# A change to a kernel

A Trainium2 kernel in raw Bass. Each change is traced through the code before it is run; then its result is given, and at the end why.

## The inputs

The reference program's inputs, by name, type and shape:

~~~text
L0_attn_X: float32 [8, 512, 128]
L0_attn_W_in: float32 [128, 4096]
L0_attn_b_in: float32 [4096]
L0_attn_W_out: float32 [1024, 128]
L0_attn_b_out: float32 [128]
L0_ffn_W1: float32 [8, 128, 512]
L0_ffn_b1: float32 [8, 512]
L0_ffn_W2: float32 [8, 512, 128]
L0_ffn_b2: float32 [8, 128]
L0_ffn_Wr: float32 [128, 8]
L0_ffn_br: float32 [8]
L1_attn_W_q: float32 [128, 128]
L1_attn_b_q: float32 [128]
L1_attn_W_k: float32 [128, 128]
L1_attn_b_k: float32 [128]
L1_attn_W_v: float32 [128, 128]
L1_attn_b_v: float32 [128]
L1_attn_W_o: float32 [128, 128]
L1_attn_b_o: float32 [128]
L1_ffn_w_router: float32 [128]
L1_ffn_w_block: float32 [128, 128]
~~~

## The kernel

This version passes the check below. Parts that the changes do not touch are left out, as marked.

~~~python
from contextlib import ExitStack
import numpy as np
import concourse.bass as bass
from concourse import mybir
ALU = mybir.AluOpType
ACT = mybir.ActivationFunctionType
AX = mybir.AxisListType
F32 = mybir.dt.float32
F32R = mybir.dt.float32r
P = 128
B, T, D = 8, 512, 128
NC = T // P
H0, E0 = 16, 64
PAIRS = H0 // 2
QUADS = H0 // 4
ATT_EPS = 1e-4
LN_EPS = 1e-5
NE, FF = 8, 512
NF = FF // P
TOP_K = 2
H1, E1 = 16, 8
LIN_EPS = 1e-6
KEEP = T * 3 // 4
NQ = B * QUADS
HR = 6
def build(nc, a, out):
    def scratch(name, shape):
        return nc.dram_tensor(name, shape, F32, kind="Internal").ap()
    x1 = scratch("x1", (B, P, NC, D))
    dsum = scratch("head_sums", (QUADS, 4, T))
    drec = scratch("head_recips", (QUADS, 2, 2, T))
    rwd = scratch("routing", (2, NE, T))
    with ExitStack() as ctx:
        def both(name, shape):
            return ctx.enter_context(nc.sbuf_tensor(name, shape, F32))
        ident = both("ident", [P, P])
        b1, b2 = both("b1", [P, NE * NF]), both("b2", [P, NE])
        wr, br, etri = both("wr", [P, NE]), both("br", [P, NE]), both("etri", [P, NE, NE])
        stats_f, mv_f = both("stats_f", [P, NC, 6]), both("mv_f", [P, NC, 2])
        std_f, rstd_f = both("std_f", [P, NC]), both("rstd_f", [P, NC])
        lg, pr = both("lg", [P, NC, NE]), both("pr", [P, NC, NE])
        m4, i4 = both("m4", [P, NC]), both("i4", [P, NC])
        gt, eq = both("gt", [P, NC, NE, NE]), both("eq", [P, NC, NE, NE])
        rank, rw = both("rank", [P, NC, NE]), both("rw", [P, NC, NE])
        holder = both("holder2", [P, 1])
        front = holder, b1, b2, wr, br, etri, stats_f, mv_f, std_f, rstd_f, lg, pr, m4, i4, gt, eq, rank, rw
        first = build_attention(nc, ctx, a, ident, x1, dsum, drec)
        build_rest(nc, ctx, a, ident, front, x1, rwd, out, first)
def product(nc, out, lhsT, rhs, start=True, stop=True):
    for i, (u, v) in enumerate(((0, 0), (1, 0), (0, 1))):
        m = nc.tensor.matmul(out, lhsT[u], rhs[v], start=start and i == 0, stop=stop and i == 2)
    return m
def fill(nc, bank, ident, n):
    for i in range(n):
        nc.tensor.matmul(bank[:, i % NC * P:(i % NC + 1) * P], ident[:, :], ident[:, :], start=True, stop=True)
def build_attention(nc, ctx, a, ident, x1, dsum, drec):
    with ExitStack() as own:
        def sb(name, shape, dt=F32):
            return own.enter_context(nc.sbuf_tensor(name, shape, dt))
        def psum(name, shape):
            return own.enter_context(nc.psum_tensor(name, shape, F32))
        def sem(name):
            return ctx.enter_context(nc.semaphore(name))
        wqkg = [sb("wqkg_h", [P, PAIRS, 3, P], F32R), sb("wqkg_l", [P, PAIRS, 3, P], F32R)]
        wv = [sb("wv_h", [P, H0 * E0], F32R), sb("wv_l", [P, H0 * E0], F32R)]
        bv = sb("bv", [P, H0 * E0])
        xs = [sb("xh", [P, 2, T], F32R), sb("xl", [P, 2, T], F32R)]
        xa = sb("xa", [P, NC, D])
        query = sb("query", [P, 3, T])
        key = sb("key", [P, 3, T])
        sqq = sb("sqq", [P, 2, T])
        sqk = sb("sqk", [P, 2, T])
        qrow = sb("qrow", [P, 2, T], F32R)
        krow = sb("krow", [P, 2, 2, T], F32R)
        high = sb("high", [P, T], F32R)
        head = sb("head", [P, 2, 32])
        row = sb("row", [P, 2, 4])
        row_one = sb("row_one", [P, 2, 2])
        row_any = sb("row_any", [P, 2, 2])
        both_one = sb("both_one", [P, 2])
        both_any = sb("both_any", [P, 2])
        row_low = sb("row_low", [P, 1])
        stats = sb("stats", [P, NC, 6])
        mv = sb("mv", [P, NC, 2])
        std = sb("std", [P, NC])
        rstd = sb("rstd", [P, NC])
        holder = sb("holder", [P, 1])
        w = sb("w", [P, 2, 4, NC, T])
        wout = sb("wout", [P, PAIRS, D])
        bqkg = sb("bqkg", [P, PAIRS, 3])
        bout = sb("bout", [P, 1])
        ones = sb("ones", [P, 32])
        gT = sb("gT", [P, PAIRS, T])
        hT = sb("hT", [P, 2, 2, T])
        vt = sb("vt", [P, NC, H0 * E0])
        wsum = sb("wsum", [P, 4, T])
        srow = sb("srow", [P, T])
        ssum = sb("ssum", [P, 4 * T // P])
        srec = sb("srec", [P, 4 * T // P])
        oT = sb("oT", [P, T])
        xc = sb("xc", [P, NC, D])
        sc = psum("sc", [P, 2, 2, T])
        pj = psum("pj", [P, 3, T])
        av = psum("av", [P, T])
        s_w_in = sem("s_w_in")
        s_rest_in = sem("s_rest_in")
        s_rest_h = sem("s_rest_h")
        s_rest_l = sem("s_rest_l")
        s_wv_in = sem("s_wv_in")
        s_in = sem("s_in")
        s_late_in = sem("s_late_in")
        s_ident = sem("s_ident")
        s_wsplit = sem("s_wsplit")
        s_ones = sem("s_ones")
        s_xa = sem("s_xa")
        s_stats = sem("s_stats")
        s_mv = sem("s_mv")
        s_std = sem("s_std")
        s_rstd = sem("s_rstd")
        s_xn = sem("s_xn")
        s_xs = sem("s_xs")
        s_pj = sem("s_pj")
        s_pj_free = sem("s_pj_free")
        s_sq = sem("s_sq")
        s_row = sem("s_row")
        s_high = sem("s_high")
        s_sc = sem("s_sc")
        s_d2 = sem("s_d2")
        s_sqrt = sem("s_sqrt")
        s_ln = sem("s_ln")
        s_w = sem("s_w")
        s_added = sem("s_added")
        s_av = sem("s_av")
        s_gated = sem("s_gated")
        s_sum_out = sem("s_sum_out")
        s_sum_in = sem("s_sum_in")
        s_rec = sem("s_rec")
        s_rec_out = sem("s_rec_out")
        s_bc = sem("s_bc")
        s_hT = sem("s_hT")
        s_xc = sem("s_xc")
        s_x1_out = sem("s_x1_out")
        N_LATE = 3
        PERIODS = range(-1, NQ + 3)
        SLOTS = 4
        Q0, K0, G0, Q1, K1, G1 = range(6)
        def bank_uses(j, k):
            names = []
            b, q = divmod(j, QUADS)
            if j + 1 < NQ:
                names += [("p", j + 1, i) for i in (((Q0, K0), (Q1, K1), (G0,), (G1,))[k])]
            if k == 0 and 0 <= j - 2 < NQ:
                names.append(("sum", j - 2))
            if k == 1 and q == 1 and b < B:
                names += [("v", b, n) for n in range(4, 8)]
            if k == 1 and 0 <= j - 3 < NQ:
                names.append(("out", j - 3))
            if k == 2 and q == 2 and b >= 1:
                names.append(("out_t", b - 1))
            if k == 2 and q == 2 and b + 1 < B:
                names += [("turn", b + 1, h) for h in range(2)]
            if k == 2 and j + 1 < NQ:
                names += [("q2", j + 1), ("k2", j + 1)]
            if k == 3 and q == 0 and b < B:
                names += [("v", b, n) for n in range(4)]
            return names
        use = {("turn", 0, 0): 0, ("turn", 0, 1): 1}
        for j in PERIODS:
            for k in range(SLOTS):
                for name in bank_uses(j, k):
                    use[name] = len(use)
        def weights_to_split():
            n, first = PAIRS * 3 * P, PAIRS * 3 * P // QUADS
            staged = w[:, 1].rearrange("p u c t -> p (u c t)")
            qkg = [m[:, :, :, :].rearrange("p g i e -> p (g i e)") for m in wqkg]
            return ((staged[:, 0:first], qkg[0][:, 0:first], qkg[1][:, 0:first]),
                    (staged[:, first:2 * first], qkg[0][:, first:2 * first], qkg[1][:, first:2 * first]),
                    (staged[:, n:n + H0 * E0], wv[0][:, :], wv[1][:, :]),
                    (staged[:, 2 * first:n], qkg[0][:, 2 * first:], qkg[1][:, 2 * first:]))
        def sync(sp):
            X = a["X"].rearrange("(b c p) d -> b p c d", c=NC, p=P)
            def load_x(tile, b, sem):
                sp.dma_start(tile[:, :, :], X[b]).then_inc(sem, 16)
            load_x(xa, 0, s_xa)
            sp.dma_start(ident[:, :], a["c_ident"]).then_inc(s_ident, 16)
            n = PAIRS * 3 * P
            staged = w[:, 1].rearrange("p u c t -> p (u c t)")
            W = a["W_qkg"].rearrange("p g i e -> p (g i e)")
            sp.dma_start(staged[:, 0:n // QUADS], W[:, 0:n // QUADS]).then_inc(s_w_in, 16)
            sp.dma_start(bqkg[:, :, :], a["b_qkg"]).then_inc(s_in, 16)
            sp.dma_start(staged[:, n // QUADS:n], W[:, n // QUADS:]).then_inc(s_rest_in, 16)
            sp.dma_start(staged[:, n:n + H0 * E0], a["W_v"]).then_inc(s_wv_in, 16)
            sp.dma_start(bv[:, :], a["b_v"].partition_broadcast(P)).then_inc(s_late_in, 16)
            sp.dma_start(wout[:, :, :], a["W_out"].rearrange("(g p) d -> p g d", p=P)).then_inc(s_late_in, 16)
            sp.dma_start(bout[:, :], a["b_out"].rearrange("(p o) -> p o", o=1)).then_inc(s_late_in, 16)
            load_x(xc, 0, s_xc)
            sp.wait_ge(s_pj, use["turn", 0, 1] + 1)
            load_x(xa, 1, s_xa)
            def normalizer(j):
                q = j % QUADS
                sp.wait_ge(s_pj_free, use["sum", j] + 1)
                sp.dma_start(dsum[q], srow[0:P:32, :]).then_inc(s_sum_out, 16)
                sp.wait_ge(s_sum_out, 16 * (j + 1))
                sp.dma_start(ssum[:, :], dsum[q].rearrange("u t -> (u t)").rearrange("(p k) -> p k", p=P)).then_inc(s_sum_in, 16)
                sp.wait_ge(s_rec, j + 1)
                sp.dma_start(drec[q].rearrange("r v t -> (r v t)").rearrange("(p k) -> p k", p=P), srec[:, :]).then_inc(s_rec_out, 16)
                sp.wait_ge(s_rec_out, 16 * (j + 1))
                for v in range(2):
                    sp.dma_start(hT[64 * v:64 * v + 64, j % 2, :, :],
                                 drec[q, :, v, :].partition_broadcast(64)).then_inc(s_bc, 16)
            def store_x1(b):
                sp.wait_ge(s_pj_free, use["out_t", b] + 1)
                sp.dma_start(x1[b], xc[:, :, :]).then_inc(s_x1_out, 16)
                sp.wait_ge(s_x1_out, 16 * (b + 1))
            for j in range(NQ - 3):
                normalizer(j)
                b, q = divmod(j, QUADS)
                if q == 0 and b >= 1:
                    store_x1(b - 1)
                    load_x(xc, b, s_xc)
                if q == 2 and b + 2 < B:
                    sp.wait_ge(s_pj, use["turn", b + 1, 1] + 1)
                    load_x(xa, b + 2, s_xa)
            return normalizer, store_x1
        def gpsimd(pool):
            nc.gpsimd.memset(ones[:, :], 1.0).then_inc(s_ones, 1)
            nc.gpsimd.memset(head[:, :, :], 0.0).then_inc(s_ones, 1)
            pool.wait_ge(s_ones, 2)
            for v in range(2):
                nc.gpsimd.memset(head[64 * v:64 * v + 64, v, :], 1.0).then_inc(s_ones, 1)
            source, hi, lo = weights_to_split()[0]
            pool.wait_ge(s_ones, 4)
            pool.wait_ge(s_wsplit, 1)
            nc.gpsimd.tensor_tensor(lo, source, hi.bitcast(F32), ALU.subtract).then_inc(s_wsplit, 1)
            def squares(j, r):
                g = 2 * j + r
                pool.wait_ge(s_pj_free, use["p", j, 3 * r] + 1)
                if j >= 1:
                    pool.wait_ge(s_pj, use["q2", j - 1] + 1)
                nc.gpsimd.tensor_tensor(sqq[:, r, :], query[:, g % 3, :], query[:, g % 3, :], ALU.mult).then_inc(s_sq, 1)
                pool.wait_ge(s_pj_free, use["p", j, 3 * r + 1] + 1)
                if j >= 1:
                    pool.wait_ge(s_pj, use["k2", j - 1] + 1)
                nc.gpsimd.tensor_tensor(sqk[:, r, :], key[:, g % 3, :], key[:, g % 3, :], ALU.mult).then_inc(s_sq, 1)
            def add_chunks(j, u):
                n = 3 * (4 * j + u)
                pool.wait_ge(s_w, 4 * j + u + 1)
                if j >= 1:
                    pool.wait_ge(s_pj, use["sum", j - 1] + 1)
                nc.gpsimd.tensor_tensor(wsum[:, u, :], w[:, j % 2, u, 0, :], w[:, j % 2, u, 1, :], ALU.add).then_inc(s_added, 1)
                for c in (2, 3):
                    pool.wait_ge(s_added, n + c - 1)
                    nc.gpsimd.tensor_tensor(wsum[:, u, :], wsum[:, u, :], w[:, j % 2, u, c, :], ALU.add).then_inc(s_added, 1)
            def normalize(j):
                q = j % QUADS
                pool.wait_ge(s_bc, 32 * (j + 1))
                pool.wait_ge(s_gated, 2 * (j + 1))
                nc.gpsimd.tensor_tensor(hT[:, j % 2, :, :], hT[:, j % 2, :, :],
                                        gT[:, 2 * q:2 * q + 2, :], ALU.mult).then_inc(s_hT, 1)
            for j in range(-1, NQ):
                if 0 <= j - 3 < NQ:
                    normalize(j - 3)
                if j + 1 < NQ:
                    squares(j + 1, 0)
                    squares(j + 1, 1)
                if j == -1:
                    for k, (source, hi, lo) in enumerate(weights_to_split()[1:]):
                        pool.wait_ge(s_rest_h, k + 1)
                        nc.gpsimd.tensor_tensor(lo, source, hi.bitcast(F32), ALU.subtract).then_inc(s_rest_l, 1)
                if 0 <= j - 1 < NQ:
                    for u in range(4):
                        add_chunks(j - 1, u)
            return normalize
        def tensor(pe):
            def bank(name):
                n = use[name]
                if n >= 3:
                    pe.wait_ge(s_pj_free, n - 2)
                return n % 3
            def turn(b):
                pe.wait_ge(s_xn, NC * (b + 1))
                for h in range(2):
                    n = bank(("turn", b, h))
                    for c in range(2 * h, 2 * h + 2):
                        m = nc.tensor.transpose(pj[:, n, c % 2 * P:(c % 2 + 1) * P], xa[:, c, :], ident[:, :])
                    m.then_inc(s_pj, 1)
            def values(b, n):
                c, h = divmod(n, 2)
                if n == 0 and b == 0:
                    pe.wait_ge(s_rest_l, 2)
                product(nc, pj[:, bank(("v", b, n)), :], [x[:, b % 2, c * P:(c + 1) * P] for x in xs],
                        [v[:, h * T:(h + 1) * T] for v in wv]).then_inc(s_pj, 1)
            def projection(j, i):
                b, q = divmod(j, QUADS)
                if q == 0 and i == Q0:
                    pe.wait_ge(s_pj_free, use["turn", b, 1] + 1)
                if i == Q0 and j in (1, 2):
                    pe.wait_ge(s_rest_l, 2 * j - 1)
                product(nc, pj[:, bank(("p", j, i)), :], [m[:, 2 * q + i // 3, i % 3, :] for m in wqkg],
                        [x[:, b % 2, :] for x in xs]).then_inc(s_pj, 1)
            def squared_lengths(j, name, squares):
                n = bank((name, j))
                pe.wait_ge(s_sq, 4 * j + 4)
                for u in range(4):
                    m = nc.tensor.matmul(pj[32 * u:32 * u + 32, n, :], head[:, u // 2, :], squares[:, u % 2, :],
                                         start=True, stop=True)
                m.then_inc(s_pj, 1)
            def distances(j, k):
                g = 2 * j + k // 2
                if k == 0:
                    pe.wait_ge(s_high, 4 * j + 3)
                if k == 2:
                    pe.wait_ge(s_pj_free, use["k2", j] + 1)
                halves = [slice(64 * v, 64 * v + 64) for v in range(2)]
                for i in range(2):
                    c = 2 * k % NC + i
                    if 8 * j + 2 * k >= 2:
                        pe.wait_ge(s_d2, 8 * j + 2 * k + i - 1)
                    for v in range(2):
                        nc.tensor.matmul(sc[:, i, v, :], krow[halves[v], j % 2, g % 2, c * P:(c + 1) * P],
                                         qrow[halves[v], j % 2, :], start=True, stop=False)
                for i in range(2):
                    c = 2 * k % NC + i
                    for v in range(2):
                        m = nc.tensor.matmul(sc[:, i, v, :], key[halves[v], g % 3, c * P:(c + 1) * P],
                                             query[halves[v], g % 3, :], start=False, stop=True)
                    m.then_inc(s_sc, 1)
            def weighted_values(j, r):
                g = 2 * (j % QUADS) + r
                pe.wait_ge(s_w, 4 * j + 2 * r + 2)
                if j % QUADS == 0 and r == 0:
                    pe.wait_ge(s_pj_free, use["v", j // QUADS, 7] + 1)
                if 2 * j + r >= 1:
                    pe.wait_ge(s_gated, 2 * j + r)
                for c in range(NC):
                    for v in range(2):
                        m = nc.tensor.matmul(av[64 * v:64 * v + 64, :], vt[:, c, (2 * g + v) * E0:(2 * g + v + 1) * E0],
                                             w[:, j % 2, 2 * r + v, c, :], start=(c == 0), stop=(c == NC - 1))
                m.then_inc(s_av, 1)
            def sums(j):
                n = bank(("sum", j))
                if j == NQ - 2:
                    fill(nc, pj[:, n, :], ident, 10)
                pe.wait_ge(s_added, 12 * (j + 1))
                for u in range(4):
                    m = nc.tensor.matmul(pj[32 * u:32 * u + 32, n, :], ones[:, :], wsum[:, u, :], start=True, stop=True)
                m.then_inc(s_pj, 1)
            def last_sums():
                n = bank(("sum", NQ - 1))
                pe.wait_ge(s_w, 4 * NQ)
                for c in range(NC):
                    for u in range(4):
                        m = nc.tensor.matmul(pj[32 * u:32 * u + 32, n, :], ones[:, :], w[:, (NQ - 1) % 2, u, c, :],
                                             start=(c == 0), stop=(c == NC - 1))
                m.then_inc(s_pj, 1)
            def output(j):
                n = bank(("out", j))
                if j == 0:
                    pe.wait_ge(s_late_in, 16 * N_LATE)
                if j == NQ - 3:
                    fill(nc, pj[:, n, :], ident, 4)
                pe.wait_ge(s_hT, j + 1)
                for r in range(2):
                    m = nc.tensor.matmul(pj[:, n, :], wout[:, 2 * (j % QUADS) + r, :], hT[:, j % 2, r, :],
                                         start=(r == 0), stop=(r == 1))
                m.then_inc(s_pj, 1)
            def turn_output(b):
                n = bank(("out_t", b))
                pe.wait_ge(s_pj_free, use["out", QUADS * b + QUADS - 1] + 1)
                for c in range(NC):
                    m = nc.tensor.transpose(pj[:, n, c * P:(c + 1) * P], oT[:, c * P:(c + 1) * P], ident[:, :])
                m.then_inc(s_pj, 1)
            def step(j, k):
                b, q = divmod(j, QUADS)
                if 0 <= j < NQ:
                    distances(j, k)
                if j + 1 < NQ:
                    for i in ((Q0, K0), (Q1, K1), (G0,), (G1,))[k]:
                        projection(j + 1, i)
                if k == 0 and 0 <= j - 2 < NQ:
                    sums(j - 2)
                if k == 1 and q == 1 and b < B:
                    for n in range(4, 8):
                        values(b, n)
                if k == 1 and 0 <= j - 3 < NQ:
                    output(j - 3)
                if k == 2 and 0 <= j - 1 < NQ:
                    weighted_values(j - 1, 0)
                if k == 2 and q == 2 and b >= 1:
                    turn_output(b - 1)
                if k == 2 and q == 2 and b + 1 < B:
                    turn(b + 1)
                if k == 2 and j + 1 < NQ:
                    squared_lengths(j + 1, "q2", sqq)
                    squared_lengths(j + 1, "k2", sqk)
                if k == 3 and 0 <= j - 1 < NQ:
                    weighted_values(j - 1, 1)
                if k == 3 and q == 0 and b < B:
                    for n in range(4):
                        values(b, n)
            pe.wait_ge(s_ident, 16)
            fill(nc, pj[:, use["turn", 0, 0], :], ident, 12)
            turn(0)
            fill(nc, pj[:, use["turn", 0, 1] + 1, :], ident, 5)
            pe.wait_ge(s_wsplit, 2)
            pe.wait_ge(s_ones, 4)
            for j in range(-1, NQ):
                for k in range(SLOTS):
                    step(j, k)
            return weighted_values, sums, last_sums, output, turn_output
        def vector(dve):
            def bank(name):
                n = use[name]
                dve.wait_ge(s_pj, n + 1)
                return n % 3
            def norm_stats(b):
                dve.wait_ge(s_xa, 16 * (b + 1))
                layernorm_stats(nc, dve, xa, 0, stats, mv, b, s_stats, s_mv, holder[:, :])
            def norm_apply(b):
                layernorm_apply(nc, dve, xa, 0, xa, mv, std[:, :], rstd[:, :], b, s_std, s_rstd, s_xn)
            def turned(b):
                for h in range(2):
                    n = bank(("turn", b, h))
                    half = slice(h * T // 2, (h + 1) * T // 2)
                    nc.vector.tensor_copy(xs[0][:, b % 2, half], pj[:, n, 0:T // 2]).then_inc(s_xs, 1)
                    dve.wait_ge(s_xs, 2 * b + h + 1)
                    nc.vector.tensor_tensor(xs[1][:, b % 2, half], pj[:, n, 0:T // 2], xs[0][:, b % 2, half].bitcast(F32),
                                            ALU.subtract).then_inc(s_pj_free, 1)
            def values(b, n):
                c, h = divmod(n, 2)
                if b == 0 and n == 0:
                    dve.wait_ge(s_late_in, 16 * N_LATE)
                cols = slice(h * T, (h + 1) * T)
                nc.vector.tensor_tensor(vt[:, c, cols], pj[:, bank(("v", b, n)), :], bv[:, cols], ALU.add).then_inc(s_pj_free, 1)
            def projection(j, i):
                q = j % QUADS
                r, part = divmod(i, 3)
                s = (2 * j + r) % 3
                source, bias = pj[:, bank(("p", j, i)), :], bqkg[:, 2 * q + r, part:part + 1]
                if part == 0:
                    nc.vector.tensor_scalar(query[:, s, :], source, bias, -2.0, ALU.add, ALU.mult).then_inc(s_pj_free, 1)
                elif part == 1:
                    nc.vector.tensor_scalar(key[:, s, :], source, bias, None, ALU.add).then_inc(s_pj_free, 1)
                else:
                    if j >= QUADS:
                        dve.wait_ge(s_hT, j - QUADS + 1)
                    nc.vector.tensor_scalar(gT[:, 2 * q + r, :], source, bias, None, ALU.add).then_inc(s_pj_free, 1)
            def row_factors():
                dve.wait_ge(s_ident, 16)
                nc.vector.tensor_reduce(row[:, :, :], ident[:, :].rearrange("p (v r k) -> p r k v", v=2, r=2)[:, :, 0:4, :],
                                        AX.X, ALU.add).then_inc(s_row, 1)
                dve.wait_ge(s_row, 1)
                nc.vector.tensor_tensor(row_one[:, :, :], row[:, :, 0:4:2], row[:, :, 1:4:2], ALU.subtract).then_inc(s_row, 1)
                nc.vector.tensor_tensor(row_any[:, :, :], row[:, :, 0:4:2], row[:, :, 1:4:2], ALU.add).then_inc(s_row, 1)
                nc.vector.tensor_tensor(row_low[:, :], row[:, 0, 1:2], row[:, 1, 1:2], ALU.add).then_inc(s_row, 1)
                dve.wait_ge(s_row, 4)
                nc.vector.tensor_tensor(both_one[:, :], row_one[:, 0, :], row_one[:, 1, :], ALU.add).then_inc(s_row, 1)
                nc.vector.tensor_tensor(both_any[:, :], row_any[:, 0, :], row_any[:, 1, :], ALU.add).then_inc(s_row, 1)
                nc.vector.tensor_scalar(row_low[:, :], row_low[:, :], 0.25, None, ALU.mult).then_inc(s_row, 1)
                dve.wait_ge(s_row, 7)
                nc.vector.tensor_scalar(both_any[:, :], both_any[:, :], 0.25, None, ALU.mult).then_inc(s_row, 1)
                dve.wait_ge(s_row, 8)
            def high_rows(source, factor, one):
                nc.vector.tensor_scalar(high[:, :], source, factor, one, ALU.mult, ALU.add).then_inc(s_high, 1)
            def query_rows(j):
                if j >= 1:
                    dve.wait_ge(s_pj_free, use["k2", j - 1] + 1)
                source = pj[:, bank(("q2", j)), :]
                high_rows(source, both_any[:, 0:1], both_one[:, 1:2])
                dve.wait_ge(s_high, 4 * j + 1)
                if j >= 2:
                    dve.wait_ge(s_sc, 8 * (j - 1))
                nc.vector.scalar_tensor_tensor(qrow[:, j % 2, :], source, row_low[:, 0:1], high[:, :].bitcast(F32),
                                               ALU.mult, ALU.subtract).then_inc(s_pj_free, 1)
            def key_rows(j):
                dve.wait_ge(s_pj_free, use["q2", j] + 1)
                source = pj[:, bank(("k2", j)), :]
                for r in range(2):
                    if r == 1:
                        dve.wait_ge(s_high, 4 * j + 3)
                    high_rows(source, row_any[:, r, 1:2], row_one[:, r, 0:1])
                    dve.wait_ge(s_high, 4 * j + 2 * r + 2)
                    nc.vector.scalar_tensor_tensor(krow[:, j % 2, r, :], source, row[:, r, 3:4], high[:, :].bitcast(F32),
                                                   ALU.mult, ALU.subtract).then_inc((s_high, s_pj_free)[r], 1)
            def distances(j, k):
                s, r = j % 2, k // 2
                if j >= 2:
                    dve.wait_ge(s_added, 12 * (j - 2) + 6 * r + 6)
                for i in range(2):
                    c = 2 * k % NC + i
                    dve.wait_ge(s_sc, 8 * j + 2 * k + i + 1)
                    nc.vector.tensor_scalar(w[:, s, 2 * r:2 * r + 2, c, :], sc[:, i, :, :], 0.0, None,
                                            ALU.max).then_inc(s_d2, 1)
            def weighted_values(j, r):
                g = 2 * (j % QUADS) + r
                dve.wait_ge(s_av, 2 * j + r + 1)
                dve.wait_ge(s_pj_free, use["p", j, 3 * r + 2] + 1)
                nc.vector.tensor_tensor(gT[:, g, :], av[:, :], gT[:, g, :], ALU.mult).then_inc(s_gated, 1)
            def sums(j):
                if j >= 1:
                    dve.wait_ge(s_sum_out, 16 * j)
                nc.vector.tensor_scalar(srow[:, :], pj[:, bank(("sum", j)), :], ATT_EPS, None, ALU.add).then_inc(s_pj_free, 1)
            def reciprocals(j):
                dve.wait_ge(s_sum_in, 16 * (j + 1))
                nc.vector.reciprocal(srec[:, :], ssum[:, :]).then_inc(s_rec, 1)
            def output(j):
                n = bank(("out", j))
                if j % QUADS == 0:
                    nc.vector.tensor_scalar(oT[:, :], pj[:, n, :], bout[:, 0:1], None, ALU.add).then_inc(s_pj_free, 1)
                else:
                    dve.wait_ge(s_pj_free, use["out", j - 1] + 1)
                    nc.vector.tensor_tensor(oT[:, :], oT[:, :], pj[:, n, :], ALU.add).then_inc(s_pj_free, 1)
            def add_output(b):
                n = bank(("out_t", b))
                dve.wait_ge(s_xc, 16 * (b + 1))
                nc.vector.tensor_tensor(xc[:, :, :], xc[:, :, :], pj[:, n, :].rearrange("p (c d) -> p c d", c=NC),
                                        ALU.add).then_inc(s_pj_free, 1)
            def step(j, k):
                b, q = divmod(j, QUADS)
                if 0 <= j < NQ:
                    distances(j, k)
                if k == 3 and j + 1 < NQ:
                    key_rows(j + 1)
                if j + 1 < NQ:
                    for i in ((Q0, K0), (Q1, K1), (G0,), (G1,))[k]:
                        projection(j + 1, i)
                if k == 0 and 0 <= j - 2 < NQ:
                    sums(j - 2)
                if k == 0 and q == 2 and b + 1 < B:
                    norm_apply(b + 1)
                if k == 1 and q == 1 and b < B:
                    for n in range(4, 8):
                        values(b, n)
                    if b + 1 < B:
                        norm_stats(b + 1)
                if k == 1 and 0 <= j - 3 < NQ:
                    output(j - 3)
                if k == 2 and 0 <= j - 1 < NQ:
                    weighted_values(j - 1, 0)
                if k == 2 and q == 2 and b >= 1:
                    add_output(b - 1)
                if k == 2 and 0 <= j - 2 < NQ:
                    reciprocals(j - 2)
                if k == 2 and q == 2 and b + 1 < B:
                    turned(b + 1)
                if k == 2 and j + 1 < NQ:
                    query_rows(j + 1)
                if k == 3 and 0 <= j - 1 < NQ:
                    weighted_values(j - 1, 1)
                if k == 3 and q == 0 and b < B:
                    for n in range(4):
                        values(b, n)
            norm_stats(0)
            norm_apply(0)
            turned(0)
            row_factors()
            dve.wait_ge(s_in, 16)
            for j in range(-1, NQ - 1):
                for k in range(SLOTS):
                    step(j, k)
            return step, weighted_values, sums, reciprocals, output, add_output
        def scalar(act):
            def square_roots(j):
                for u in range(4):
                    r, v = divmod(u, 2)
                    act.wait_ge(s_d2, 8 * j + 4 * r + 4)
                    nc.scalar.activation(w[:, j % 2, u, :, :], w[:, j % 2, u, :, :], ACT.Sqrt).then_inc(s_sqrt, 1)
            def logarithm(j, u):
                act.wait_ge(s_sqrt, j * 4 + u + 1)
                nc.scalar.activation(w[:, j % 2, u, :, :], w[:, j % 2, u, :, :], ACT.Ln, bias=ATT_EPS).then_inc(s_ln, 1)
            def power(j, u):
                act.wait_ge(s_ln, j * 4 + u + 1)
                nc.scalar.activation(w[:, j % 2, u, :, :], w[:, j % 2, u, :, :], ACT.Exp, scale=-2.0).then_inc(s_w, 1)
            def weights(j):
                b, q = divmod(j, QUADS)
                square_roots(j)
                if q == 1 and b + 1 < B:
                    root(nc, act, std[:, :], mv, b + 1, s_mv, s_std)
                nc.scalar.preload_act_table_set("natural_log_exp_and_others")
                logarithm(j, 0)
                for u in range(4):
                    if u < 3:
                        logarithm(j, u + 1)
                    power(j, u)
            root(nc, act, std[:, :], mv, 0, s_mv, s_std)
            (first, first_hi, _), (second, second_hi, _), (values, values_hi, _), (rest, rest_hi, _) = weights_to_split()
            act.wait_ge(s_w_in, 16)
            nc.scalar.copy(first_hi, first).then_inc(s_wsplit, 1)
            act.wait_ge(s_rest_in, 16)
            nc.scalar.copy(second_hi, second).then_inc(s_rest_h, 1)
            act.wait_ge(s_wv_in, 16)
            nc.scalar.copy(values_hi, values).then_inc(s_rest_h, 1)
            nc.scalar.copy(rest_hi, rest).then_inc(s_rest_h, 1)
            for j in range(NQ - 1):
                weights(j)
            return square_roots, logarithm, power
        signals = {"use": use, "pj": s_pj, "pj_free": s_pj_free, "d2": s_d2, "added": s_added, "gated": s_gated, "x1_out": s_x1_out}
        return sync, gpsimd, tensor, vector, scalar, signals
def layernorm_stats(nc, dve, x, b, stats, mv, n, s_stats, s_mv, holder):
    nc.vector.memset(holder, 0.0)
    for c in range(NC):
        nc.vector.bn_stats(stats[:, c, :], chunk(x, b, c)).then_inc(s_stats, 1)
    dve.wait_ge(s_stats, NC * (n + 1))
    nc.vector.memset(holder, 0.0)
    for c in range(NC):
        nc.vector.bn_aggr(mv[:, c, :], stats[:, c, :]).then_inc(s_mv, 1)
def layernorm_apply(nc, dve, x, b, xn, mv, std, rstd, n, s_std, s_rstd, s_xn):
    dve.wait_ge(s_std, n + 1)
    nc.vector.reciprocal(rstd, std).then_inc(s_rstd, 1)
    dve.wait_ge(s_rstd, n + 1)
    for c in range(NC):
        nc.vector.tensor_scalar(xn[:, c, :], chunk(x, b, c), mv[:, c, 0:1], rstd[:, c:c + 1],
                                ALU.subtract, ALU.mult).then_inc(s_xn, 1)
def root(nc, act, std, mv, n, s_mv, s_std):
    act.wait_ge(s_mv, NC * (n + 1))
    nc.scalar.activation(std, mv[:, :, 1], ACT.Sqrt, bias=LN_EPS).then_inc(s_std, 1)
def chunk(x, b, c):
    return x[:, bass.ds(b * NC + c, 1), :].rearrange("p o d -> p (o d)")
def build_rest(nc, ctx, a, ident, front, x1, rwd, out, first):
    att_sync, att_gpsimd, att_tensor, att_vector, att_scalar, att = first
    use = att["use"]
    holder, b1, b2, wr, br, etri, stats_f, mv_f, std_f, rstd_f, lg, pr, m4, i4, gt, eq, rank, rw = front
    with ExitStack() as own:
        def sb(name, shape, dt=F32):
            return own.enter_context(nc.sbuf_tensor(name, shape, dt))
        def psum(name, shape):
            return own.enter_context(nc.psum_tensor(name, shape, F32))
        w1 = sb("w1", [P, NE, FF])
        w2 = sb("w2", [P, NE * NF, D])
        hr = sb("hr", [P, HR, T])
        x_first = sb("x_first", [P, NC, D])
        rwT = sb("rwT", [NE, T])
        w1s = [sb("w1_h", [P, NE, FF], F32R), sb("w1_l", [P, NE, FF], F32R)]
        xs = [sb("xs_h", [P, 2, T], F32R), sb("xs_l", [P, 2, T], F32R)]
        xn_f = sb("xn_f", [P, NC, D])
        xT_f = sb("xT_f", [P, T])
        ye = sb("ye", [P, T])
        rb0 = sb("rb0", [P, NE, T])
        yT = sb("yT", [P, T])
        x = sb("x", [P, B * NC, D])
        rb1 = sb("rb1", [P, NE, T])
        rb = [rb0, rb1]
        wq = sb("wq", [P, D])
        bq = sb("bq", [P, 1])
        wkv = sb("wkv", [P, 2 * D])
        bkv = sb("bkv", [P, 2 * D])
        wo = sb("wo", [P, D])
        bo = sb("bo", [P, D])
        wrt = sb("wrt", [P, D])
        wblk = sb("wblk", [P, D])
        dec = sb("dec", [P, NC])
        hmask = sb("hmask", [P, D + H1])
        ttri = sb("ttri", [P, (2 * NC - 1) * P])
        stats_t = sb("stats_t", [P, NC, 6])
        mv_t = sb("mv_t", [P, NC, 2])
        std_t = sb("std_t", [P, NC])
        rstd_t = sb("rstd_t", [P, NC])
        xn_t = sb("xn_t", [P, NC, D])
        xT_t = sb("xT_t", [P, T])
        qT = sb("qT", [P, T])
        kv = sb("kv", [P, NC, 2 * D + 1])
        kvm = sb("kvm", [P, D + H1])
        den = sb("den", [P, NC, H1])
        rden = sb("rden", [P, NC, H1])
        o1 = sb("o1", [P, NC, D])
        o1T = sb("o1T", [P, T])
        prod = sb("prod", [P, NC, D])
        score = sb("score", [P, NC])
        scr = w1[:, :, :].rearrange("p (i c) t -> p i c t", i=2)
        above = sb("above", [P, 2, NC])
        keep = sb("keep", [P, 2, NC])
        w2s = [sb("w2_h", [P, NE * NF // 2, D], F32R), sb("w2_l", [P, NE * NF // 2, D], F32R)]
# ... lines 673 to 683 left out
        S = {n: ctx.enter_context(nc.semaphore("r_" + n)) for n in names}
        in_w1 = [ctx.enter_context(nc.semaphore(f"s_in_w1_{e}")) for e in range(NE)]
        in_w2 = [ctx.enter_context(nc.semaphore(f"s_in_w2_{e}")) for e in range(NE)]
        NU = NE * NF
        AHEAD = 6
# ... lines 689 to 699 left out
        N_F = 13
        N_T, N_R = 11, 4
        LATE = B - 2
        def spare(i):
            return rb0[:, i, :].rearrange("p (c d) -> p c d", c=NC)
        def xn_of(t):
            return spare(2) if t == B - 1 else xn_t[:, :, :]
        def gel_of(t):
            return spare(0) if t == LATE else o1[:, :, :]
        def res_of(t):
            return spare(1) if t == LATE else prod[:, :, :]
        def score_row(t):
            return z[:, 0, :] if t == LATE else tb[:, 1, :]
        def block_bank(t):
            return z[:, 1, :] if t == LATE else tb[:, 0, :]
        def over(t, n):
            t = t[tuple(slice(None) for _ in t.shape)]
            return t.unsqueeze(len(t.shape)).to_broadcast(list(t.shape) + [n])
        def every(t, n):
            t = t[tuple(slice(None) for _ in t.shape)]
            return t.unsqueeze(1).to_broadcast([t.shape[0], n] + list(t.shape[1:]))
        def in_parts(n):
            return n >= NU and n % 2 == 1
        nat = "p (c d) -> p c d"
        def front_bank(f):
            return y[:, 1, :] if f == 0 else fa[:, :]
# ... lines 726 to 729 left out
            def load_experts(es):
                for e in es:
                    sp.dma_start(w1[:, e, :], a["W1"][e]).then_inc(in_w1[e], 16)
                    sp.dma_start(w2[:, e * NF:(e + 1) * NF, :], a["W2"][e].rearrange("(k p) d -> p k d", p=P)).then_inc(in_w2[e], 16)
# ... lines 734 to 741 left out
            def store(t):
                sp.wait_ge(S["res"], t + 1)
                sp.dma_start(out[t].rearrange("(c p) d -> p c d", p=P), res_of(t)).then_inc(S["out_dma"], 16)
# ... lines 745 to 785 left out
            def root_f(f):
                root(nc, act, std_f[:, :], mv_f, f, S["mv_f"], S["std_f"])
            def turned_f(f):
                act.wait_ge(S["turn_f"], f + 1)
                nc.scalar.copy(xT_f[:, :], front_bank(f)).then_inc(S["xT_f"], 1)
            def exponential(f):
                act.wait_ge(S["chain_f"], N_F * f + 3)
                nc.scalar.activation(pr[:, :, :], lg[:, :, :], ACT.Exp).then_inc(S["exp"], 1)
            def turned_routing(f):
                act.wait_ge(S["rwT_ps"], f + 1)
                if f >= 1:
                    act.wait_ge(S["rwd"], 16 * f)
                nc.scalar.copy(rwT[:, :], front_bank(f)[0:NE, :]).then_inc(S["rwT"], 1)
            def root_t(t, n):
                root(nc, act, std_t[:, :], mv_t, 2 * t + n, S["mv_t"], S["std_t"])
            def turned_t(t, n):
                act.wait_ge(S["turn_t"], 2 * t + n + 1)
                nc.scalar.copy(xT_t[:, :], ta[:, :]).then_inc(S["xT_t"], 1)
            def relu_q(t):
                act.wait_ge(S["qT_ps"], t + 1)
                nc.scalar.activation(qT[:, :], ta[:, :], ACT.Relu, bias=bq[:, 0:1]).then_inc(S["qT"], 1)
            def turned_o1(t):
                act.wait_ge(S["o1T_ps"], t + 1)
                nc.scalar.copy(o1T[:, :], ta[:, :]).then_inc(S["o1T"], 1)
            def gelu(t):
                act.wait_ge(S["blk"], t + 1)
                if t == LATE:
                    act.wait_ge(S["ye"], NE * (t + 1))
                nc.scalar.activation(gel_of(t), block_bank(t).rearrange(nat, c=NC), ACT.Gelu_apprx_tanh).then_inc(S["gel"], 1)
# ... lines 815 to 878 left out
        def _(pe):
# ... lines 880 to 890 left out
            def logits(f):
                pe.wait_ge(S["xT_f"], f + 1)
                for c in range(NC):
                    m = nc.tensor.matmul(front_bank(f)[:, c * NE:(c + 1) * NE], xT_f[:, c * P:(c + 1) * P], wr[:, :],
                                         start=(c == 0), stop=True, skip_group_check=True)
                m.then_inc(S["logits"], 1)
            def turn_routing(f):
                pe.wait_ge(S["rw"], f + 1)
                for c in range(NC):
                    m = nc.tensor.transpose(front_bank(f)[0:NE, c * P:(c + 1) * P], rw[:, c, :], ident[:, :])
                m.then_inc(S["rwT_ps"], 1)
            def turn_sum(t):
                pe.wait_ge(S["ya"], (NE - 1) * (t + 1))
                pe.wait_ge(S["rwT"], min(t + 2, B))
                for c in range(NC):
                    m = nc.tensor.transpose(fa[:, c * P:(c + 1) * P], yT[:, c * P:(c + 1) * P], ident[:, :])
                m.then_inc(S["yT_ps"], 1)
            def turn_t(t, n):
                pe.wait_ge(S["xn_t"], NC * (2 * t + n + 1))
                for c in range(NC):
                    m = nc.tensor.transpose(ta[:, c * P:(c + 1) * P], xn_of(t)[:, c, :], ident[:, :])
                m.then_inc(S["turn_t"], 1)
# ... lines 913 to 921 left out
            def keys_values(t):
                pe.wait_ge(S["kv"], t + 1)
                pe.wait_ge(S["qT"], t + 1)
                for c in range(NC):
                    m = nc.tensor.matmul(ta[:, 0:D + 1], kv[:, c, 0:D], kv[:, c, D:2 * D + 1], start=(c == 0), stop=(c == NC - 1))
                m.then_inc(S["kvm_ps"], 1)
            def numerators(t):
                pe.wait_ge(S["kvm"], t + 1)
                for c in range(NC):
                    m = nc.tensor.matmul(tb[:, c // 2, (c % 2) * 2 * D:(c % 2) * 2 * D + D + H1], qT[:, c * P:(c + 1) * P],
                                         kvm[:, :], start=(c % 2 == 0), stop=True, skip_group_check=True)
                m.then_inc(S["nd_ps"], 1)
            def turn_o1(t):
                pe.wait_ge(S["o1"], t + 1)
                for c in range(NC):
                    m = nc.tensor.transpose(ta[:, c * P:(c + 1) * P], o1[:, c, :], ident[:, :])
                m.then_inc(S["o1T_ps"], 1)
            def linear_output(t):
                pe.wait_ge(S["o1T"], t + 1)
                for c in range(NC):
                    m = nc.tensor.matmul(tb[:, 0, c * P:(c + 1) * P], o1T[:, c * P:(c + 1) * P], wo[:, :],
                                         start=(c == 0), stop=True, skip_group_check=True)
                m.then_inc(S["y1_ps"], 1)
# ... lines 945 to 951 left out
            def processed(t):
                pe.wait_ge(S["xT_t"], 2 * t + 2)
                for c in range(NC):
                    m = nc.tensor.matmul(block_bank(t)[:, c * P:(c + 1) * P], xT_t[:, c * P:(c + 1) * P], wblk[:, :],
                                         start=(c == 0), stop=True, skip_group_check=True)
                m.then_inc(S["blk"], 1)
# ... lines 958 to 986 left out
            def idle(t, n):
                if t == B - 1:
                    pe.wait_ge(S["ye"], NE * B - 1)
                    fill(nc, y[:, 0, :], ident, n)
            def step(b, k):
# ... lines 992 to 1039 left out
                if (b, k) == (0, 7):
                    output(NQ - 2)
                if (b, k) == (0, 16):
                    output(NQ - 1)
                if (b, k) == (0, 18):
                    turn_output(B - 1)
                if b < B:
                    n = b * NU + k
                    expert(n)
                    if n + AHEAD < B * NU:
                        hidden(n + AHEAD)
            weighted_values, sums, last_sums, output, turn_output = att_tensor(pe)
            sums(NQ - 2)
            output(NQ - 3)
            turn_f(0)
            fill(nc, z[:, 0, :], ident, 3)
# ... lines 1056 to 1066 left out
        def _(dve):
            V = nc.vector
            place = {}
            def link(chain, ins):
                place[chain] = place.get(chain, 0) + 1
                ins.then_inc(S[chain], 1)
                dve.wait_ge(S[chain], place[chain])
# ... lines 1074 to 1080 left out
            def front_norm(f):
                source, i = (x, f) if f else (x_first, 0)
                layernorm_apply(nc, dve, source, i, xn_f, mv_f, std_f[:, :], rstd_f[:, :], f, S["std_f"], S["rstd_f"], S["xn_f"])
            def lf(f, ins):
                link("chain_f", ins)
            def lt(t, ins):
                link("chain_t", ins)
            def lr(t, ins):
                link("chain_l" if t == LATE else "chain_t", ins)
            def softmax_start(f):
                dve.wait_ge(S["logits"], f + 1)
                lf(f, V.tensor_tensor(lg[:, :, :], front_bank(f)[:, 0:NC * NE].rearrange("p (c e) -> p c e", c=NC),
                                      every(br, NC), ALU.add))
                lf(f, V.tensor_reduce(m4[:, :], lg[:, :, :], AX.X, ALU.max))
                lf(f, V.tensor_tensor(lg[:, :, :], lg[:, :, :], over(m4, NE), ALU.subtract))
            def softmax_end(f):
                dve.wait_ge(S["exp"], f + 1)
                lf(f, V.tensor_reduce(m4[:, :], pr[:, :, :], AX.X, ALU.add))
                lf(f, V.reciprocal(i4[:, :], m4[:, :]))
                lf(f, V.tensor_tensor(pr[:, :, :], pr[:, :, :], over(i4, NE), ALU.mult))
# ... lines 1101 to 1107 left out
            def routing(f):
                lf(f, V.tensor_reduce(rank[:, :, :], gt[:, :, :, :], AX.X, ALU.add))
                lf(f, V.scalar_tensor_tensor(rw[:, :, :], rank[:, :, :], float(TOP_K), pr[:, :, :], ALU.is_lt, ALU.mult))
                lf(f, V.tensor_reduce(m4[:, :], rw[:, :, :], AX.X, ALU.add))
                lf(f, V.reciprocal(i4[:, :], m4[:, :]))
                V.tensor_tensor(rw[:, :, :], rw[:, :, :], over(i4, NE), ALU.mult).then_inc(S["rw"], 1)
            def hand_over(f):
                dve.wait_ge(S["xT_f"], f + 1)
                V.tensor_copy(xs[0][:, f % 2, :], xT_f[:, :]).then_inc(S["xs"], 1)
                dve.wait_ge(S["xs"], 2 * f + 1)
                V.tensor_tensor(xs[1][:, f % 2, :], xT_f[:, :], xs[0][:, f % 2, :].bitcast(F32), ALU.subtract).then_inc(S["xs"], 1)
            def add_experts(t):
                dve.wait_ge(S["yT_ps"], t + 1)
                xc = x[:, t * NC:(t + 1) * NC, :]
                lt(t, V.tensor_tensor(xc, xc, fa[:, :].rearrange(nat, c=NC), ALU.add))
            def tail_stats(t, n):
                layernorm_stats(nc, dve, x, t, stats_t, mv_t, 2 * t + n, S["stats_t"], S["mv_t"], holder[:, :])
            def tail_norm(t, n):
                layernorm_apply(nc, dve, x, t, xn_of(t), mv_t, std_t[:, :], rstd_t[:, :], 2 * t + n,
                                S["std_t"], S["rstd_t"], S["xn_t"])
            def add_kv_bias(t):
                dve.wait_ge(S["kv_ps"], t + 1)
                lt(t, V.tensor_tensor(kv[:, :, 0:2 * D], tb[:, :, :].rearrange("p g (c d) -> p (g c) d", c=2),
                                      every(bkv, NC), ALU.add))
            def decayed_keys(t):
                V.scalar_tensor_tensor(kv[:, :, 0:D], kv[:, :, 0:D], 0.0, over(dec, D), ALU.max, ALU.mult).then_inc(S["kv"], 1)
            def mask_heads(t):
                dve.wait_ge(S["kvm_ps"], t + 1)
                V.tensor_tensor(kvm[:, 0:D], ta[:, 0:D], hmask[:, 0:D], ALU.mult)
                V.tensor_scalar(kvm[:, D:D + H1], hmask[:, D:D + H1], ta[:, D:D + 1], None, ALU.mult).then_inc(S["kvm"], 1)
            nd = tb[:, :, :].rearrange("p g (c d) -> p (g c) d", c=2)
            def denominators(t):
                dve.wait_ge(S["nd_ps"], t + 1)
                if t == 0:
                    dve.wait_ge(S["eps_dec"], 2)
                lt(t, V.tensor_tensor(den[:, :, :], nd[:, :, D:D + H1], over(eps_dec, H1), ALU.add))
                lt(t, V.reciprocal(rden[:, :, :], den[:, :, :]))
            def divide(t):
                V.tensor_tensor(o1[:, :, :].rearrange("p c (h e) -> p c h e", e=E1),
                                nd[:, :, 0:D].rearrange("p c (h e) -> p c h e", e=E1), over(rden, E1), ALU.mult).then_inc(S["o1"], 1)
            def add_bias(t):
                xc = x[:, t * NC:(t + 1) * NC, :]
                lt(t, V.tensor_tensor(xc, xc, every(bo, NC), ALU.add))
            def add_linear(t):
                xc = x[:, t * NC:(t + 1) * NC, :]
                dve.wait_ge(S["y1_ps"], t + 1)
                lt(t, V.tensor_tensor(xc, xc, tb[:, 0, :].rearrange(nat, c=NC), ALU.add))
# ... lines 1155 to 1168 left out
            def kept(t):
                lr(t, V.tensor_tensor(above[:, 0, :], above[:, 0, :], above[:, 1, :], ALU.add))
                V.tensor_scalar(keep[:, 0, :], above[:, 0, :], float(KEEP), None, ALU.is_lt)
                lr(t, V.tensor_scalar(keep[:, 1, :], above[:, 0, :], float(KEEP), None, ALU.is_ge))
            def result_others(t):
                for c in range(NC):
                    ins = V.scalar_tensor_tensor(res_of(t)[:, c, :], xn_of(t)[:, c, :], keep[:, 1, c:c + 1], chunk(x, t, c), ALU.mult, ALU.add)
                lr(t, ins)
            def result_kept(t):
                dve.wait_ge(S["gel"], t + 1)
                for c in range(NC):
                    ins = V.scalar_tensor_tensor(res_of(t)[:, c, :], gel_of(t)[:, c, :], keep[:, 0, c:c + 1], res_of(t)[:, c, :], ALU.mult, ALU.add)
                ins.then_inc(S["res"], 1)
            def split_w1(e):
                dve.wait_ge(in_w1[e], 16)
                V.tensor_copy(w1s[0][:, e, :], w1[:, e, :]).then_inc(S["w1s"], 1)
                dve.wait_ge(S["w1s"], 2 * e + 1)
                V.tensor_tensor(w1s[1][:, e, :], w1[:, e, :], w1s[0][:, e, :].bitcast(F32), ALU.subtract).then_inc(S["w1s"], 1)
# ... lines 1187 to 1204 left out
            def add_weighed(g):
                b, e = g // NE, g % NE
                if e:
                    dve.wait_ge(S["ye"], g + 1)
                    V.tensor_tensor(yT[:, :], yT[:, :], ye[:, :], ALU.add).then_inc(S["ya"], 1)
            def step(b, k):
# ... lines 1211 to 1280 left out
                if (b, k) == (0, 8):
                    output(NQ - 2)
                    dve.wait_ge(S["in_b2"], 16)
                if (b, k) == (0, 12):
                    reciprocals(NQ - 1)
                if (b, k) == (0, 20):
                    output(NQ - 1)
                if (b, k) == (0, 21):
                    add_output(B - 1)
                if b == 0 and k >= 24:
# ... lines 1291 to 1293 left out
                    split_w2(k - 24)
            att_step, weighted_values, sums, reciprocals, output, add_output = att_vector(dve)
            att_step(NQ - 1, 0)
            dve.wait_ge(S["in_x"], 16)
# ... lines 1298 to 1302 left out
            sums(NQ - 2)
            output(NQ - 3)
            dve.wait_ge(S["turn_f"], 1)
            V.tensor_copy(xT_f[:, :], front_bank(0)).then_inc(S["xT_f"], 1)
# ... lines 1307 to 1336 left out
def kernel(**inputs):
# ... lines 1338 to 1360 left out
    a = {k: nc.dram_tensor(f"in_{k}", v.shape, F32, kind="ExternalInput").ap() for k, v in arrays.items()}
    out = nc.dram_tensor("out", (B, T, D), F32, kind="ExternalOutput").ap()
# ... lines 1363 to 1366 left out
~~~

## The check

Each version is built for the chip and then run in the instruction-level simulator with its race detector on. The run must end, and the outputs must be finite and agree with the reference within bounds. A version can fail by a data race, a semaphore race, a deadlock, NaN or inf, wrong values, a read of memory that it has not written, or a refusal by the build. The simulator fills memory that was never written with NaN and refuses most reads of bytes that still belong to an earlier tile.

## Change 1, to the kernel above

~~~diff
--- before.py
+++ after.py
@@ -144,17 +144,18 @@
         PERIODS = range(-1, NQ + 3)
         SLOTS = 4
         Q0, K0, G0, Q1, K1, G1 = range(6)
+        BY_SLOT = (Q0, K0, G0), (Q1, K1, G1), (), ()
         def bank_uses(j, k):
             names = []
             b, q = divmod(j, QUADS)
-            if j + 1 < NQ:
-                names += [("p", j + 1, i) for i in (((Q0, K0), (Q1, K1), (G0,), (G1,))[k])]
             if k == 0 and 0 <= j - 2 < NQ:
                 names.append(("sum", j - 2))
+            if k == 1 and 0 <= j - 3 < NQ:
+                names.append(("out", j - 3))
+            if j + 1 < NQ:
+                names += [("p", j + 1, i) for i in BY_SLOT[k]]
             if k == 1 and q == 1 and b < B:
                 names += [("v", b, n) for n in range(4, 8)]
-            if k == 1 and 0 <= j - 3 < NQ:
-                names.append(("out", j - 3))
             if k == 2 and q == 2 and b >= 1:
                 names.append(("out_t", b - 1))
             if k == 2 and q == 2 and b + 1 < B:
@@ -374,16 +375,16 @@
                 b, q = divmod(j, QUADS)
                 if 0 <= j < NQ:
                     distances(j, k)
-                if j + 1 < NQ:
-                    for i in ((Q0, K0), (Q1, K1), (G0,), (G1,))[k]:
-                        projection(j + 1, i)
                 if k == 0 and 0 <= j - 2 < NQ:
                     sums(j - 2)
+                if k == 1 and 0 <= j - 3 < NQ:
+                    output(j - 3)
+                if j + 1 < NQ:
+                    for i in BY_SLOT[k]:
+                        projection(j + 1, i)
                 if k == 1 and q == 1 and b < B:
                     for n in range(4, 8):
                         values(b, n)
-                if k == 1 and 0 <= j - 3 < NQ:
-                    output(j - 3)
                 if k == 2 and 0 <= j - 1 < NQ:
                     weighted_values(j - 1, 0)
                 if k == 2 and q == 2 and b >= 1:
@@ -521,11 +522,13 @@
                     distances(j, k)
                 if k == 3 and j + 1 < NQ:
                     key_rows(j + 1)
-                if j + 1 < NQ:
-                    for i in ((Q0, K0), (Q1, K1), (G0,), (G1,))[k]:
-                        projection(j + 1, i)
                 if k == 0 and 0 <= j - 2 < NQ:
                     sums(j - 2)
+                if k == 1 and 0 <= j - 3 < NQ:
+                    output(j - 3)
+                if j + 1 < NQ:
+                    for i in BY_SLOT[k]:
+                        projection(j + 1, i)
                 if k == 0 and q == 2 and b + 1 < B:
                     norm_apply(b + 1)
                 if k == 1 and q == 1 and b < B:
@@ -533,8 +536,6 @@
                         values(b, n)
                     if b + 1 < B:
                         norm_stats(b + 1)
-                if k == 1 and 0 <= j - 3 < NQ:
-                    output(j - 3)
                 if k == 2 and 0 <= j - 1 < NQ:
                     weighted_values(j - 1, 0)
                 if k == 2 and q == 2 and b >= 1:
~~~

### Trace

1. The hunks in order.
   - New tuple `BY_SLOT = (Q0, K0, G0), (Q1, K1, G1), (), ()`. It is a local of `build_attention`, placed after `Q0..G1` exist and seen by its closures.
   - `bank_uses`: `sum` and `out` come before the projections. G0 moves from slot 2 to 0 and G1 from 3 to 1. This touches the `use` numbers and hence the pj bank `n % 3` and the s_pj/s_pj_free targets.
   - `tensor` `step`: the same order of `sums`, `output`, projections. The old `output` place goes.
   - `vector` `step`: the same order, in two hunks.
   No shape, buffer or semaphore is added.

2. Do the three orders agree? A mismatch would break `use`.
   - k=0: sum, Q0, K0, G0 in all three; `norm_apply` uses no pj.
   - k=1: out, Q1, K1, G1, v4..v7 in all three.
   - k=2: out_t, turn 0, turn 1, q2, k2. PE issues that order. Vector does `add_output`, `turned`, `query_rows`, and takes k2 through `key_rows` first in slot 3.
   - k=3: only v0..v3, after k2.
   Each use has one s_pj and one s_pj_free increment (key_rows only at r=1), so the counts follow the indices.

3. First trip, j=-1, where `divmod` gives q=3. The turns are 0 and 1. Then Q0=2, K0=3, G0=4, Q1=5, K1=6, G1=7, q2=8, k2=9. The second startup `fill` uses index 2, bank 2, as does Q0 next on the same engine. `pe.wait_ge(s_pj_free, n - 2)` makes K0 wait for 1 and G0 for 2, both from `turned(0)`. q2 (8) waits for 6, so Q1 is freed. k2 (9) waits for 7, K1. Vector needs nothing later from PE to free those.

4. Middle trip, j=6: can G0 in slot 0 block Vector? `projection(7, G0)` waits `s_hT >= 4`, which is `normalize(3)`. Pool runs it first in iteration 6, before `squares(7, ...)`. It waits `s_bc >= 128` and `s_gated >= 8`. The former needs `sums(3)` and `reciprocals(3)`, Vector step 5 slots 0 and 2. The latter is weighted_values(3), step 4. Sync sits before them at worst in `load_x`: after normalizer(2) it waits turn(1), step 2. Pool's iteration 5 ends with `add_chunks(4)`, needing s_w from step 4's distances and sum(3) on PE at step 5. Nothing depends on step 6, so no cycle forms.

5. Does that wait still protect gT? G0 of j=7 writes column 2*3+0=6, last used by j=3. `normalize(3)` reads it, and `s_hT >= 4` follows that read. The reader of the new value, `weighted_values(7, 0)`, waits `use["p", 7, 2] + 1`, now simply reached sooner. Ordered both ways.

6. Earlier `sums(j-2)` on PE: at step 6, `s_added >= 60` means add_chunks(4), Pool iteration 5, after squares(6). Those squares need Q and K of step 5 only. ACT's weights(4) has q=0; for q=1 (j=5) its `root` needs norm_stats from step 5 slot 1, before step 7 wants it. Vector `sums(4)` waits `s_sum_out >= 64`, normalizer(3), available as in step 4. srow stays guarded.

7. Earlier `output(j-3)`: PE waits `s_hT`, which does not need Q1 or K1 of this step. In slot 2 `turn_output` waits for out(4b-1) freed; Vector does that in slot 1 of the same step without needing PE's slot 2. hT reuse: output(j-2) is taken by Vector at step j+1, before `reciprocals(j)` at step j+2, which gates the overwriting broadcast.

8. query/key reuse: Q1(j+1) writes slot (2j+3)%3, held by group 2j. PE reads group 2j in distances(j,0) and (j,1), both issued before Q1, and the Trainium skill's TensorE page has matmuls complete in program order, so s_pj from Q1 covers them. Q0(j+1) replaces group 2j-1, last read in step j-1.

9. Weight splits: Q0 is still first for each j, so `if i == Q0 and j in (1, 2)` precedes K0, G0 and the rest. Values keep `s_rest_l >= 2`.

10. Slot 3 with q=0: v0 waits for G1, v1 for q2, v2 for k2. `key_rows` frees k2 after `distances(j, 3)` on Vector, whose PE half precedes values. No cycle. Vector's new neighbours (among them distances then sums, sums then Q0, output then Q1, G1 then values) share no destination; oT keeps its `use["out", j - 1] + 1` wait.

11. Last trips: j=30 has the final projections. From j=31 the uses are sums, outs and out_t only, and the total before is unchanged, so tail indices and banks equal the old ones. Parts of `build_rest`'s `step` and setup are left out; printed calls keep sums(30), output(29), output(30), output(31), turn_output(7).

12. Weighing: no fault was met. The riskiest new access is the early gT write in slot 0, closed by `dve.wait_ge(s_hT, j - QUADS + 1)`, whose producers all lie in earlier steps. The forecast is a pass.

Verdict before the run: it passes the check (chance of passing: 95 in 100).

### Result

The version passed the check. It also gave the right result on a Trainium2 chip.

## Why change 1 passed

A near version failed with a data race:

~~~text
RaceCondition: Single-core race (core 0)
WRITE(query) without proper synchronization with prior op READ(query) which is PE instruction #71, but this WRITE is only synchronized with PE instructions through #64.
Prior Instruction I-3793 :  PE Matmult out=[dt.float32@sc_set+1024:[[2048, 128], [1, 512]]] in=[dt.float32@query_set:[[1536, 64], [1, 512]], dt.float32@key_set+384:[[1536, 64], [1, 128]]] start_tensor_calc=False stop_tensor_calc=True tile_size=(64, 128) tile_position=(0, 0) 
[cut]
~~~

From that version to this one:

~~~diff
--- before.py
+++ after.py
@@ -145,14 +145,14 @@
         SLOTS = 4
         Q0, K0, G0, Q1, K1, G1 = range(6)
-        BY_SLOT = (Q0, K0, Q1), (K1, G0, G1), (), ()
+        BY_SLOT = (Q0, K0, G0), (Q1, K1, G1), (), ()
         def bank_uses(j, k):
             names = []
             b, q = divmod(j, QUADS)
+            if k == 0 and 0 <= j - 2 < NQ:
+                names.append(("sum", j - 2))
             if k == 1 and 0 <= j - 3 < NQ:
                 names.append(("out", j - 3))
             if j + 1 < NQ:
                 names += [("p", j + 1, i) for i in BY_SLOT[k]]
-            if k == 0 and 0 <= j - 2 < NQ:
-                names.append(("sum", j - 2))
             if k == 1 and q == 1 and b < B:
                 names += [("v", b, n) for n in range(4, 8)]
@@ -376,4 +376,6 @@
                 if 0 <= j < NQ:
                     distances(j, k)
+                if k == 0 and 0 <= j - 2 < NQ:
+                    sums(j - 2)
                 if k == 1 and 0 <= j - 3 < NQ:
                     output(j - 3)
@@ -381,6 +383,4 @@
                     for i in BY_SLOT[k]:
                         projection(j + 1, i)
-                if k == 0 and 0 <= j - 2 < NQ:
-                    sums(j - 2)
                 if k == 1 and q == 1 and b < B:
                     for n in range(4, 8):
@@ -523,4 +523,6 @@
                 if k == 3 and j + 1 < NQ:
                     key_rows(j + 1)
+                if k == 0 and 0 <= j - 2 < NQ:
+                    sums(j - 2)
                 if k == 1 and 0 <= j - 3 < NQ:
                     output(j - 3)
@@ -528,6 +530,4 @@
                     for i in BY_SLOT[k]:
                         projection(j + 1, i)
-                if k == 0 and 0 <= j - 2 < NQ:
-                    sums(j - 2)
                 if k == 0 and q == 2 and b + 1 < B:
                     norm_apply(b + 1)
~~~

The easiest place to break is `query`, which has three slots for two groups per step. `projection(j + 1, Q1)` writes slot `(2*j + 3) % 3`, still holding group 2j, which `distances(j, 0)` and `distances(j, 1)` read. Vector's order against PE there comes from `dve.wait_ge(s_pj, n + 1)` on Q1's own product and from the `s_sc` waits of the `distances` calls that Vector has already run.

In the near version `BY_SLOT = (Q0, K0, Q1), ...` put that product in slot 0, before `distances(j, 1)` on both engines, so neither wait covered the reads of `distances(j, 1)`. The message fits: `key_set+384` is c=3 of slot 0 and `sc_set+1024` is i=1, v=0, which is `distances(0, 1)`. Its `query` read is PE #71, while the write is ordered only through #64. The writing instruction is cut, but the counts name it. PE issues 12 + 4 + 5 matmuls and transposes at startup, 18 + 8 in step -1, 8 in `distances(0, 0)` and 9 for Q0, K0 and Q1. So #64 is the last matmul of Q1's product for j=1, and #71 is the seventh matmul of `distances(0, 1)`. The write is `projection(1, Q1)` on Vector, with s = 3 % 3 = 0.

Here `BY_SLOT = (Q0, K0, G0), (Q1, K1, G1), (), ()` puts Q1 in slot 1, after `distances(j, k)`. The Trainium skill states that matmuls complete in program order, so Q1's `s_pj` increment covers both reads. Vector's own `distances(j, 1)`, which runs before that write, has also waited for them through `s_sc`. Moving G0 early is safe through the `s_hT` wait, whose producer needs nothing later. The move of `sums` is not what that message concerns.

The trace in hindsight. The forecast was right, and step 8 decided it: both `distances` reads "issued before Q1".

Step 6 names too late a first need in "before step 7 wants it": `norm_apply(2)` at step 6, slot 0, already waits for that root, and `weighted_values(5, 0)` wants weights(5) in step 6, slot 2. No cycle follows, since `norm_stats(2)` is in step 5.

Step 12 errs in "producers all lie in earlier steps": for j=7 the producer `normalize(3)` is first in Pool iteration 6, as step 4 says; only its inputs come earlier. Step 12 also ranks gT as riskiest, while the near failure was in `query`.

Step 11 rests partly on left-out tail lines. The pass settles that doubt for the simulator, and the correct chip run agrees.

To carry over. When a projection into a rotating buffer is moved to an earlier slot, check that the last matmul reading the old group is issued on PE before the product whose semaphore gates the overwrite.
